# A change to a kernel

A Trainium2 kernel in raw Bass. Each change is traced through the code before it is run; then its result is given, and at the end why.

## The inputs

The reference program's inputs, by name, type and shape:

~~~text
L0_attn_a_x: float32 [16, 512, 256]
L0_attn_a_Wq: float32 [256, 256]
L0_attn_a_bq: float32 [256]
L0_attn_a_Wk: float32 [256, 256]
L0_attn_a_bk: float32 [256]
L0_attn_a_Wv: float32 [256, 256]
L0_attn_a_bv: float32 [256]
L0_attn_a_phase_bias: float32 [256]
L0_attn_b_hormone_vectors: float32 [2, 64]
L0_attn_b_norm_w: float32 [256]
L0_attn_b_in_proj_w: float32 [256, 1024]
L0_attn_b_conv_w: float32 [512, 4]
L0_attn_b_conv_b: float32 [512]
L0_attn_b_x_proj_w: float32 [512, 96]
L0_attn_b_dt_proj_w: float32 [64, 512]
L0_attn_b_dt_proj_b: float32 [512]
L0_attn_b_A_log: float32 [512, 16]
L0_attn_b_D: float32 [512]
L0_attn_b_out_proj_w: float32 [512, 256]
L0_ffn_expert_weights: float32 [2048, 2]
L0_ffn_expert_indices: int32 [2048, 2]
L0_ffn_w1_A: float32 [512, 256]
L0_ffn_w1_B: float32 [512, 1024]
L0_ffn_w2_A: float32 [512, 1024]
L0_ffn_w2_B: float32 [512, 256]
~~~

## The kernel

This version passes the check below. Parts that the changes do not touch are left out, as marked.

~~~python
import concourse.bass as bass
from concourse import mybir
from contextlib import ExitStack
import math
import numpy as np
F32 = mybir.dt.float32
I32 = mybir.dt.int32
F32R = mybir.dt.float32r
ALU = mybir.AluOpType
ACT = mybir.ActivationFunctionType
P = 128
EPS = 1e-5
class Step:
    def __init__(self, base, j, items):
        self.base, self.j, self.items = base, j, items
    def has(self, o):
        return not isinstance(self.base, int) or 0 <= 2 * self.base + self.j + o < self.items
    def reuses(self, o):
        return not isinstance(self.base, int) or 2 * self.base + self.j + o >= 2
    def item(self, o):
        return 2 * self.base + (self.j + o)
    def half(self, o):
        return (self.j + o) % 2
    def turn(self, o):
        return self.base + (self.j + o) // 2
def run_steps(eng, emit, items, ahead, after=0):
    for s in range(-ahead, 2):
        emit(Step(s // 2, s % 2, items))
    pairs = (items - ahead) // 2
    with eng.Fori(1, pairs) as i:
        emit(Step(i, 0, items))
        emit(Step(i, 1, items))
    for s in range(2 * pairs, items + after):
        emit(Step(s // 2, s % 2, items))
def attention(nc, x, wqkT, wvT, bqk, bv, phase, inv_wl, ident, x1):
    NB, S, D = x.shape
    TT, KT = S // P, D // P
    NF = 2 * KT
    MAGIC = 1.5 * 2.0 ** 23
    C1 = 6.28125
    C2 = 2.0 * math.pi - C1
    PI_IN = 3.1415925
    with ExitStack() as ctx:
        def sb(name, shape, dt=F32):
            return ctx.enter_context(nc.sbuf_tensor("a_" + name, shape, dt))
        def sem(name):
            return ctx.enter_context(nc.semaphore("a_" + name))
# ... lines 48 to 79 left out
        ps_t = [ctx.enter_context(nc.psum_tensor(f"a_ps_t{r}", [P, 512], F32)) for r in range(2)]
        ring = [ctx.enter_context(nc.psum_tensor(f"a_ring{r}", [P, 512], F32)) for r in range(2)]
        ps_s = [ctx.enter_context(nc.psum_tensor(f"a_ps_s{r}", [P, 512], F32)) for r in range(2)]
        ps_o = [ctx.enter_context(nc.psum_tensor(f"a_ps_o{r}", [P, 512], F32)) for r in range(2)]
# ... lines 84 to 110 left out
        def rows(t, b):
            return t[bass.ds(b, 1), :, :].rearrange("a (t p) d -> p (a t) d", p=P)
        block = ctx.enter_context(nc.Block())
        @block.sync
        def _(sp):
            sp.dma_start(id_sb[:, :], ident).then_inc(w_loaded, 16)
            sp.dma_start(w_raw[:, :, 0:2 * D], wqkT.rearrange("(k p) e -> p k e", p=P)).then_inc(w_loaded, 16)
            sp.dma_start(w_raw[:, :, 2 * D:3 * D], wvT.rearrange("(k p) e -> p k e", p=P)).then_inc(w_loaded, 16)
            sp.dma_start(b_v[:, :], bv.to_broadcast([P, D])).then_inc(w_loaded, 16)
            sp.dma_start(bqk_c[:, :], bqk).then_inc(w_loaded, 16)
            sp.dma_start(wl_c[:, :], inv_wl).then_inc(w_loaded, 16)
# ... lines 122 to 143 left out
            def emit(st):
                if st.has(3):
                    h = st.half(3)
                    pool.wait_ge(var_done, st.item(3) + 1)
                    nc.gpsimd.tensor_tensor(rstd[h][:, :], var_eps[h][:, :], neg_half[:, :],
                                            ALU.pow).then_inc(rstd_done, 1)
                if st.has(1):
                    h, b = st.half(1), st.item(1)
                    pool.wait_ge(trig_high, 2 * b + 1)
                    nc.gpsimd.tensor_tensor(trig_lo[h][:, 0:NF, :], trig[:, 0:NF, :],
                                            trig_hi[h][:, 0:NF, :].bitcast(F32), ALU.subtract).then_inc(sin_low, 1)
            run_steps(pool, emit, NB, 3)
        @block.vector
        def _(dve):
# ... lines 158 to 168 left out
            def emit(st):
# ... lines 170 to 175 left out
                if st.has(1):
# ... lines 177 to 179 left out
                    for v in range(2):
                        dve.wait_ge(ring_full[v], 3 * b + 3)
                        nc.vector.tensor_tensor(vals[h][:, 2 * v:2 * v + 2, 0:D],
                                                ring[v][:, :].rearrange("p (t d) -> p t d", d=D),
                                                b_v[:, :].unsqueeze(1).to_broadcast([P, 2, D]),
                                                ALU.add).then_inc(ring_free[v], 1)
                    for r in range(2):
# ... lines 187 to 253 left out
        def _(act):
            act.wait_ge(shift_set, 5)
            def emit(st):
# ... lines 257 to 273 left out
                if st.has(1):
# ... lines 275 to 284 left out
                    nc.scalar.activation(trig[:, NF:2 * NF, :], cos_in[:, :, :], ACT.Sin, bias=half_pi[:, 0:1],
                                         scale=-1.0).then_inc(trig_in_used, 1)
                    nc.scalar.activation(trig_hi[h][:, 0:NF, :], trig[:, 0:NF, :], ACT.Copy)\
                        .then_inc(trig_high, 1)
                    act.wait_ge(trig_in_used, 3 * b + 3)
                    nc.scalar.activation(trig_hi[h][:, NF:2 * NF, :], trig[:, NF:2 * NF, :], ACT.Copy)\
                        .then_inc(trig_high, 1)
            run_steps(act, emit, NB, 3)
# ... lines 293 to 296 left out
            def take(st, use):
                r = use % 2
                pe.wait_ge(ring_free[r], 3 * st.item(1) + use // 2)
                return r
# ... lines 301 to 358 left out
AXIS = mybir.AxisListType
ROUTE = {}
def expert_ffn(nc, tag, x, weights, indices, experts, w1aT, w1b, w2aT, w2b, ident):
    D = x.shape[2]
    TOK, TOPK = weights.shape
    ER, FF = w1b.shape
    E = experts.shape[1]
    R = ER // E
    TS = 256
    HS = TS // P
    NT, KT, FT = TOK // P, D // P, FF // P
    NC = TOPK * NT
    MT = (TOK * TOPK + E * (TS - 1)) // TS
    NH = MT * HS
    QF = FT // 2
    MAGIC = 1.5 * 2.0 ** 23
    XR = 4
    YG = 4
    xf = x.rearrange("b s d -> (b s) d")
    first = "slots" not in ROUTE
    if first:
        ROUTE["slots"] = nc.dram_tensor("r_slots", [P, NH], I32, kind="Internal").ap()
        ROUTE["places"] = nc.dram_tensor("r_places", [P, NC], I32, kind="Internal").ap()
        ROUTE["owner"] = nc.dram_tensor("r_owner", [1, MT], I32, kind="Internal").ap()
    held = []
    y_rows = nc.dram_tensor(tag + "y_rows", [MT * TS, D], F32, kind="Internal").ap()
    with ExitStack() as ctx:
        def sb(name, shape, dt=F32):
            return ctx.enter_context(nc.sbuf_tensor(tag + name, shape, dt))
        def sem(name):
            held.append(nc.alloc_semaphore(tag + name))
            return held[-1]
        def psum(name, shape):
            return ctx.enter_context(nc.psum_tensor(tag + name, shape, F32))
# ... lines 393 to 426 left out
        def load_weights(sp):
            for k in range(KT):
                for half in range(2):
                    sp.dma_start(w_1a[:, k, :, half, :],
                                 w1aT[k * P:(k + 1) * P, :].rearrange("p (e r) -> p e r", r=R)).then_inc(w_loaded, 16)
            for half in range(2):
                sp.dma_start(w_1b[half * R:(half + 1) * R, :, :], w1b.rearrange("(e r) f -> r e f", r=R))\
                    .then_inc(up_loaded, 16)
            sp.dma_start(w_2a[:, :, :], w2aT.rearrange("(q p) e -> p q e", p=P)).then_inc(down_loaded, 16)
            for half in range(2):
                sp.dma_start(w_2b[half * R:(half + 1) * R, :, :], w2b.rearrange("(e r) d -> r e d", r=R))\
                    .then_inc(down_loaded, 16)
        if first:
            with ExitStack() as one:
                r_step, r_pairs, r_list, r_stored = (sem(n) for n in ("r_step", "r_pairs", "r_list", "r_stored"))
                def rt(name, shape, dt=F32):
                    return one.enter_context(nc.sbuf_tensor(tag + "r_" + name, shape, dt))
# ... lines 444 to 467 left out
                def _(sp):
                    sp.dma_start(g_i[:, :, :], indices.rearrange("(t p) k -> p t k", p=P)).then_inc(r_loaded, 16)
                    sp.dma_start(ex_sb[:, :], experts).then_inc(r_loaded, 16)
                    sp.dma_start(id_sb[:, :], ident).then_inc(r_loaded, 16)
                    load_weights(sp)
                    sp.wait_ge(r_list, 3)
                    sp.dma_start(ROUTE["slots"], slots[:, :]).then_inc(r_stored, 16)
                    sp.dma_start(ROUTE["places"], places[:, :]).then_inc(r_stored, 16)
                    sp.dma_start(ROUTE["owner"], owner[:, :]).then_inc(r_stored, 16)
                    sp.wait_ge(r_stored, 48)
                @block.vector
                def _(dve):
# ... lines 480 to 489 left out
                    for k in range(TOPK):
                        nc.vector.tensor_tensor(hit[:, k, :, :], ex_sb[:, :].unsqueeze(1).to_broadcast([P, NT, E]),
                                                g_f[:, :, k:k + 1].to_broadcast([P, NT, E]),
                                                ALU.is_equal).then_inc(r_step, 1)
                    dve.wait_ge(r_step, 8)
# ... lines 495 to 524 left out
                    nc.vector.tensor_tensor(place_e[:, :, :], place_e[:, :, :],
                                            base[:, :].unsqueeze(1).to_broadcast([P, NC, E]),
                                            ALU.add).then_inc(r_step, 1)
                    dve.wait_ge(r_step, 20)
# ... lines 529 to 534 left out
                    nc.vector.scalar_tensor_tensor(out=token[:, :], in0=run[:, 0:NT], scalar=float(P),
                                                   in1=ps_t[:, 0, 0:1].to_broadcast([P, NT]), op0=ALU.mult,
                                                   op1=ALU.add).then_inc(r_step, 1)
                    dve.wait_ge(r_step, 22)
# ... lines 539 to 546 left out
                    nc.vector.scalar_tensor_tensor(out=row_lo[:, :], in0=row_hi[:, :], scalar=-float(P),
                                                   in1=place[:, :], op0=ALU.mult, op1=ALU.add).then_inc(r_step, 1)
                    nc.vector.tensor_tensor(is_hi[:, :, :], run[:, 0:NH].unsqueeze(1).to_broadcast([P, NC, NH]),
                                            row_hi[:, :].unsqueeze(2).to_broadcast([P, NC, NH]),
                                            ALU.is_equal).then_inc(r_step, 1)
                    dve.wait_ge(r_step, 28)
                    nc.vector.tensor_tensor(is_lo[:, :, :], run[:, :].unsqueeze(1).to_broadcast([P, NC, P]),
                                            row_lo[:, :].unsqueeze(2).to_broadcast([P, NC, P]),
                                            ALU.is_equal).then_inc(r_step, 1)
                    for k in range(TOPK):
                        part = is_hi[:, k * NT:(k + 1) * NT, :]
                        nc.vector.tensor_tensor(part, part, token[:, :].unsqueeze(2).to_broadcast([P, NT, NH]),
                                                ALU.mult).then_inc(r_step, 1)
                    nc.vector.tensor_tensor(passed[:, :, :], ends[:, :].unsqueeze(1).to_broadcast([P, MT, E]),
                                            run[:, 0:MT].unsqueeze(2).to_broadcast([P, MT, E]),
                                            ALU.is_le).then_inc(r_step, 1)
                    dve.wait_ge(r_step, 32)
# ... lines 564 to 623 left out
            def fetch(j):
                if j >= XR:
                    pool.wait_ge(xn_ready, j - XR + 1)
                for h in range(HS):
                    n = HS * j + h
                    nc.gpsimd.indirect_dma_start(xg[j % XR][:, h, :], None, xf,
                                                 bass.IndirectOffsetOnAxis(slots[:, n:n + 1], 0))\
                        .then_inc(x_got[j % XR], 16)
            def power(j):
                r = j % 2
                pool.wait_ge(eps_added, j + 1)
                if j >= 2:
                    pool.wait_ge(xn_ready, j - 1)
                nc.gpsimd.tensor_tensor(rstd[r][:, :], var_eps[r][:, :], neg_half[:, :], ALU.pow).then_inc(rstd_done, 1)
            def stage(j):
                e = pool.value_load(owner[0:1, j:j + 1], min_val=0, max_val=E - 1)
                if j >= 2:
                    pool.wait_ge(a_full, j - 1)
                nc.gpsimd.tensor_copy(s_1a[j % 2][:, :, :],
                                      w_1a[:, :, bass.ds(e, 1), :, :].rearrange("p k a h r -> p k (a h r)"))\
                    .then_inc(s_ranked, 1)
                if j >= 2:
                    pool.wait_ge(down_done, 2 * j - 2)
                nc.gpsimd.tensor_copy(s_2a[j % 2][:, :, :], w_2a[:, :, bass.ds(e * R, R)]).then_inc(s_downed, 1)
# ... lines 648 to 688 left out
            def normalise(j):
                r = j % 2
                dve.wait_ge(rstd_done, j + 1)
                if j >= 2:
                    dve.wait_ge(xT_full, j - 1)
                for h in range(HS):
                    ins = nc.vector.tensor_scalar(xn[r][:, h, :], xg[j % XR][:, h, :], mv[r][:, h, 0:1],
                                                  rstd[r][:, h:h + 1], ALU.subtract, ALU.mult)
                ins.then_inc(xn_ready, 1)
            def turned(j):
                dve.wait_ge(xT_full, j + 1)
                if j >= 2:
                    dve.wait_ge(a_full, j - 1)
                nc.vector.tensor_copy(xT[j % 2][:, :, :], ps_t[:, :, :]).then_inc(xT_ready, 1)
            def low(j):
                dve.wait_ge(a_high, j + 1)
                half = a_split[j % 2][R:P, :]
                nc.vector.tensor_tensor(half, ps_a[R:P, j % 2, :], half.bitcast(F32), ALU.subtract)\
                    .then_inc(a_ready, 1)
            def ranks_out(j):
                dve.wait_ge(down_done, 2 * j + 2)
                if j >= 2:
                    dve.wait_ge(y_full, j - 1)
                nc.vector.tensor_copy(c_sb[j % 2][:, :], ps_c[:, j % 2, :]).then_inc(c_ready, 1)
            def split(j):
                e = dve.value_load(owner[0:1, j:j + 1], min_val=0, max_val=E - 1)
                dve.wait_ge(s_high, j + 1)
                if j >= 2:
                    dve.wait_ge(up_done, 2 * j - 2)
                nc.vector.tensor_tensor(s_lo[j % 2][:, :], w_1b[:, bass.ds(e, 1), :].rearrange("p a f -> p (a f)"),
                                        s_hi[j % 2][:, :].bitcast(F32), ALU.subtract).then_inc(s_split, 1)
# ... lines 720 to 751 left out
        def _(act):
            def high(j):
                act.wait_ge(a_full, j + 1)
                if j >= 2:
                    act.wait_ge(up_done, 2 * j - 2)
                nc.scalar.activation(a_split[j % 2][:, :], ps_a[:, j % 2, :], ACT.Copy).then_inc(a_high, 1)
            def bend(j, q):
                act.wait_ge(up_done, 2 * j + q + 1)
                if j:
                    act.wait_ge(down_done, 2 * j + q - 1)
                nc.scalar.activation(hid[q][:, :, :], ps_up[q][:, :, :], ACT.Gelu).then_inc(gelu_done, 1)
            def y_out(j):
                act.wait_ge(y_full, j + 1)
                if j >= 2:
                    act.wait_ge(y_stored[j % 2], 16 * (j // 2))
                nc.scalar.activation(y_sb[j % 2][:, :, :], ps_y[:, :, :], ACT.Copy).then_inc(y_ready, 1)
            def split(j):
                e = act.value_load(owner[0:1, j:j + 1], min_val=0, max_val=E - 1)
                if j >= 2:
                    act.wait_ge(up_done, 2 * j - 2)
                nc.scalar.activation(s_hi[j % 2][:, :], w_1b[:, bass.ds(e, 1), :].rearrange("p a f -> p (a f)"),
                                     ACT.Copy).then_inc(s_high, 1)
            if not first:
                act.wait_ge(r_loaded, 64)
# ... lines 776 to 793 left out
            def turn(j):
                pe.wait_ge(xn_ready, j + 1)
                if j:
                    pe.wait_ge(xT_ready, j)
                for k in range(KT):
                    for h in range(HS):
                        ins = nc.tensor.transpose(ps_t[:, k, h * P:(h + 1) * P], xn[j % 2][:, h, k * P:(k + 1) * P],
                                                  id_sb[:, :])
                ins.then_inc(xT_full, 1)
            def ranks(j):
                pe.wait_ge(s_ranked, j + 1)
                pe.wait_ge(xT_ready, j + 1)
                if j >= 2:
                    pe.wait_ge(a_ready, j - 1)
                for k in range(KT):
                    ins = nc.tensor.matmul(ps_a[:, j % 2, :],
                                           s_1a[j % 2][:, k, :],
                                           xT[j % 2][:, k, :], start=(k == 0), stop=(k == KT - 1))
                ins.then_inc(a_full, 1)
# ... lines 813 to 838 left out
            def back(j):
                e = pe.value_load(owner[0:1, j:j + 1], min_val=0, max_val=E - 1)
                pe.wait_ge(c_ready, j + 1)
                if j:
                    pe.wait_ge(y_ready, j)
                for h in range(HS):
                    ins = nc.tensor.matmul(ps_y[:, h, :], c_sb[j % 2][:, h * P:(h + 1) * P],
                                           w_2b[:, bass.ds(e, 1), :].rearrange("p a d -> p (a d)"),
                                           start=True, stop=True)
                ins.then_inc(y_full, 1)
# ... lines 849 to 867 left out
def mamba(nc, x_in, out, w_in, conv_w, conv_b, norm_w, w_x, w_dt, b_dt, a_log, d_skip, w_out,
          pick_bc, sum_n, ident):
    NB, S, D = x_in.shape
    DI = w_out.shape[0]
    K = conv_w.shape[2]
    R = w_dt.shape[0]
    RX = w_x.shape[1]
    N = (RX - R) // 2
    TT, KT, CT = S // P, D // P, DI // P
    CH, Q = 32, P // 32
    G = N // Q
    NP = N // 2
    UN = CT * NP
    PAD = K - 1
    RING = 4
    SR = 2
    TURNS = {
        0: [("T", 0, 1), ("T", 1, 1)],
        1: [("DT", 3, 0), ("U", 0, 1)],
        2: [("U", 1, 1)],
        3: [("Y", 3, -1), ("V", 0, 1)],
        4: [("V", 1, 1)],
        5: [("U", 2, 1), ("O", 0, -1)],
        6: [("U", 3, 1), ("O", 1, -1), ("DU", 3, 0)],
        7: [("V", 2, 1)],
        8: [("V", 3, 1)],
# ... lines 894 to 898 left out
        14: [("B", 0, 1)],
        15: [("DT", 0, 1)],
        18: [("DT", 1, 1)],
        19: [("Y", 1, 0)],
        20: [("DU", 0, 1)],
        22: [("DT", 2, 1)],
        24: [("DU", 1, 1)],
        27: [("Y", 2, 0)],
        28: [("DU", 2, 1)],
    }
    order = [turn for i in sorted(TURNS) for turn in TURNS[i]]
    BANK = {(kind, k): n % 2 for n, (kind, k, _) in enumerate(order)}
    BEFORE = {(kind, k): order[n - 2] if n >= 2 else (*order[n - 2][:2], order[n - 2][2] - 1)
              for n, (kind, k, _) in enumerate(order)}
    assert len(order) % 2 == 0
    with ExitStack() as ctx:
        def sb(name, shape, dt=F32):
            return ctx.enter_context(nc.sbuf_tensor("m_" + name, shape, dt))
        def sem(name):
            return ctx.enter_context(nc.semaphore("m_" + name))
        def psum(name, shape):
            return ctx.enter_context(nc.psum_tensor("m_" + name, shape, F32))
        win = sb("win", [P, KT, 2 * DI])
        wx = sb("wx", [P, CT, RX])
        wdt = sb("wdt", [RX + 1, DI])
        wout = sb("wout", [P, CT, D])
        cw = sb("cw", [P, CT, K])
        cb = sb("cb", [P, CT])
        tap = sb("tap", [P, CT, K, P])
        nw = sb("nw", [P, KT])
        dsk = sb("dsk", [P, CT])
        aneg = sb("aneg", [P, CT, N])
        id_sb = sb("ident", [P, P])
        neg_half = sb("neg_half", [P, TT])
        minus = sb("minus", [P, TT])
        eps = sb("eps", [P, TT])
        xin = sb("xin", [P, TT, D])
        xw = sb("xw", [P, TT, D])
        stats = sb("stats", [P, TT, 6])
        mv = sb("mv", [P, TT, 2])
        rstd = sb("rstd", [P, TT])
        rrms = sb("rrms", [P, TT])
        res_scale = sb("res_scale", [P, TT])
        res_shift = sb("res_shift", [P, TT])
        h_scale = sb("h_scale", [P, TT])
        h_shift = sb("h_shift", [P, TT])
        hT = sb("hT", [P, KT, S])
        up = sb("up", [P, 2, PAD + S])
        xd = sb("xd", [RX + 1, S])
        bt = [sb(f"bt{h}", [P, N, TT]) for h in range(2)]
        sp_a = sb("sp_a", [P, S])
        sp_e = sb("sp_e", [P, S])
        sp_l = sb("sp_l", [P, S])
        dt_sb = sb("dt", [P, CT, S])
        du_sb = sb("du", [P, 2, S])
        duT = sb("duT", [P, CT, TT, P])
        u_sb = [sb(f"u{h}", [P, CT, S]) for h in range(2)]
        z_sb = [sb(f"z{h}", [P, CT, S]) for h in range(2)]
        bdiag = sb("bdiag", [P, NP // 2, 2 * TT, P])
        duB = sb("duB", [P, SR, 2, TT, P])
        c_all = sb("c_all", [P, NP, 2, S])
        decay = sb("decay", [P, RING, 2, S])
        state = sb("state", [P, RING, 2, S])
        y_sb = sb("y", [P, TT, P])
        ps_d = [psum(f"ps_d{r}", [P, 2, S]) for r in range(2)]
        ps_y = psum("ps_y", [P, TT, P])
        ps_i = psum("ps_i", [P, S])
        ps_f = [psum(f"ps_f{r}", [P, S]) for r in range(2)]
        c_rows = nc.dram_tensor("m_c_rows", [N, S], F32, kind="Internal").ap()
        w_loaded = sem("w_loaded")
        set_up = sem("set_up")
        consts_set = sem("consts_set")
        a_ready = sem("a_ready")
        a_neg = sem("a_neg")
        id_ready = sem("id_ready")
        xin_loaded = sem("xin_loaded")
        mv_done = sem("mv_done")
        norm_step = sem("norm_step")
        norm_ready = sem("norm_ready")
        res_made = sem("res_made")
        res_stored = sem("res_stored")
        xh_ready = sem("xh_ready")
        t_full, hT_ready = sem("t_full"), sem("hT_ready")
        u_full, up_ready = sem("u_full"), sem("up_ready")
        v_full, u_ready = sem("v_full"), sem("u_ready")
        z_full, z_ready = sem("z_full"), sem("z_ready")
        x_full, xd_ready = sem("x_full"), sem("xd_ready")
        b_full, bt_ready = sem("b_full"), sem("bt_ready")
        dt_full, dt_part = sem("dt_full"), sem("dt_part")
        du_full, duT_ready = sem("du_full"), sem("duT_ready")
        y_full, gated = sem("y_full"), sem("gated")
        o_full, o_added = sem("o_full"), sem("o_added")
        skipped = sem("skipped")
        sp_abs, sp_exp, sp_sum, sp_log, sp_back = (sem(n) for n in ("sp_abs", "sp_exp", "sp_sum", "sp_log", "sp_back"))
        sp_fix, dt_ready = sem("sp_fix"), sem("dt_ready")
        du_ready = sem("du_ready")
        c_stored = sem("c_stored")
        c_loaded = [sem(f"c_loaded{n}") for n in range(NP)]
        b_ready = sem("b_ready")
        scaled = sem("scaled")
        decay_ready = sem("decay_ready")
        drive_full = sem("drive_full")
        scanned = sem("scanned")
        weighed = sem("weighed")
        summed = sem("summed")
        y_out = sem("y_out")
        res_back = sem("res_back")
        stored = sem("stored")
        NW = 12 + DI // CH
        OVER = {"T": (hT_ready, KT), "U": (up_ready, CT), "V": (u_ready, CT), "Z": (z_ready, CT),
                "X": (xd_ready, 1), "B": (bt_ready, 1), "DT": (dt_part, CT), "DU": (duT_ready, CT),
                "Y": (gated, CT), "O": (o_added, 2)}
        def rows(t, b):
            return t[bass.ds(b, 1), :, :].rearrange("a (t p) d -> p (a t) d", p=P)
        def f_bank(kind, k):
            return ps_f[BANK[kind, k]]
        block = ctx.enter_context(nc.Block())
        @block.sync
        def _(sp):
            for dst, src in ((id_sb[:, :], ident), (win[:, :, :], w_in.rearrange("(k p) e -> p k e", p=P)),
                             (wx[:, :, :], w_x.rearrange("(k p) e -> p k e", p=P)),
                             (wdt[0:R, :], w_dt), (wout[:, :, :], w_out.rearrange("(k p) e -> p k e", p=P)),
                             (cw[:, :, :], conv_w), (cb[:, :], conv_b), (nw[:, :], norm_w),
                             (dsk[:, :], d_skip)):
                sp.dma_start(dst, src).then_inc(w_loaded, 16)
            for c in range(CT):
                sp.dma_start(wdt[RX:RX + 1, c * P:(c + 1) * P], b_dt[:, c:c + 1].rearrange("p c -> c p"),
                             allow_slow_non_contiguous=True).then_inc(w_loaded, 16)
            for blk in range(DI // CH):
                p0 = CH * (blk % Q)
                for q in range(Q):
                    sp.dma_start(aneg[p0:p0 + CH, blk // Q, G * q:G * q + G],
                                 a_log[:, blk, :].rearrange("(c q) g -> c q g", q=Q)[:, q, :]).then_inc(w_loaded, 16)
            def count(v):
                return v if isinstance(v, int) else sp.snap(v)
            def c_pair(st, o, n):
                b = st.item(o)
                if st.has(o - 1):
                    sp.wait_ge(weighed, UN * b - NP + n + 1)
                sp.dma_start(c_all[:, n, :, :], c_rows[2 * n:2 * n + 2, :].partition_broadcast(P))\
                    .then_inc(c_loaded[n], 16)
            def emit(st):
                if st.has(0):
                    c_pair(st, 0, NP - 2)
                if st.has(-1):
                    b = st.item(-1)
                    if st.has(1):
                        sp.wait_ge(res_stored, 16 * b + 48)
                    sp.dma_start(xw[:, :, :], rows(out, b)).then_inc(res_back, 16)
                if st.has(0):
                    c_pair(st, 0, NP - 1)
                if st.has(2):
                    b = st.item(2)
                    if st.has(1):
                        sp.wait_ge(t_full, KT * b)
                    sp.dma_start(xin[:, :, :], rows(x_in, b)).then_inc(xin_loaded, 16)
                if st.has(-1):
                    b = st.item(-1)
                    sp.wait_ge(o_added, 2 * b + 2)
                    sp.dma_start(rows(out, b), xw[:, :, :]).then_inc(stored, 16)
                if st.has(1):
                    b = st.item(1)
                    sp.wait_ge(xd_ready, b + 1)
                    for q in range(Q):
                        sp.dma_start(c_rows[G * q:G * q + G, :], xd[bass.ds(R + N + q, G, step=Q), :])\
                            .then_inc(c_stored, 16)
                if st.has(2):
                    b = st.item(2)
                    sp.wait_ge(res_made, b + 1)
                    sp.dma_start(rows(out, b), xw[:, :, :]).then_inc(res_stored, 16)
                if st.has(1):
# ... lines 1070 to 1079 left out
        def _(pool):
# ... lines 1081 to 1104 left out
            def finish_dt(st, o, k):
# ... lines 1106 to 1110 left out
                pool.wait_ge(sp_fix, n + 1)
                pool.wait_ge(dt_part, n + 1)
                nc.gpsimd.tensor_tensor(dt_sb[:, k, :], dt_sb[:, k, :], sp_l[:, :], ALU.add).then_inc(dt_ready, 1)
                pool.wait_ge(dt_ready, n + 1)
# ... lines 1115 to 1122 left out
                        pool.wait_ge(scanned, UN * b + i + 1)
                        if i < NP:
                            pool.wait_ge(c_loaded[n], 16 * (b + 1))
                        s = state[:, i % RING, :, :]
                        nc.gpsimd.tensor_tensor(s, s, c_all[:, n, :, :], ALU.mult).then_inc(weighed, 1)
                    if i == 3 and st.has(0):
                        finish_dt(st, 0, 3)
                    if i in (17, 20, 24) and st.has(1):
                        finish_dt(st, 1, (17, 20, 24).index(i))
                    if i == 15 and st.has(2):
                        norm(st)
            run_steps(pool, emit, NB, 2, 1)
        @block.vector
        def _(dve):
            dve.wait_ge(w_loaded, 16 * (9 + CT + Q * (DI // CH)))
            nc.vector.memset(neg_half[:, :], -0.5).then_inc(consts_set, 1)
            nc.vector.memset(minus[:, :], -1.0).then_inc(consts_set, 1)
            nc.vector.memset(eps[:, :], EPS).then_inc(consts_set, 1)
            nc.vector.memset(wdt[R:RX, :], 0.0).then_inc(set_up, 1)
            nc.vector.memset(xd[RX:RX + 1, :], 1.0).then_inc(set_up, 1)
            nc.vector.memset(up[:, :, 0:PAD], 0.0).then_inc(set_up, 1)
            nc.vector.memset(decay[:, :, :, 0:1], 0.0).then_inc(set_up, 1)
            for c in range(CT):
                for k in range(K):
                    nc.vector.tensor_scalar(tap[:, c, k, :], id_sb[:, :], cw[:, c, k:k + 1], None,
                                            ALU.mult).then_inc(set_up, 1)
            nc.vector.tensor_copy(ps_i[:, 0:P], id_sb[:, :]).then_inc(id_ready, 1)
            dve.wait_ge(id_ready, 1)
            dve.wait_ge(a_ready, 1)
            nc.vector.tensor_scalar(aneg[:, :, :], aneg[:, :, :], -1.0, None, ALU.mult).then_inc(a_neg, 1)
            def dt_relu(st, o, k):
                b = st.item(o)
                n = CT * b + k
                dve.wait_ge(sp_exp, n + 1)
                if st.has(o - 1):
                    dve.wait_ge(decay_ready, UN * b - UN + NP * (k + 1))
                nc.vector.scalar_tensor_tensor(out=dt_sb[:, k, :], in0=f_bank("DT", k)[:, :], scalar=0.0,
                                               in1=sp_e[:, :], op0=ALU.max, op1=ALU.add).then_inc(dt_part, 1)
            def y_read(st, o, c):
                b = st.item(o)
                dve.wait_ge(summed, UN * b + NP * (c + 1))
                if c or st.has(o - 1):
                    dve.wait_ge(y_full, CT * b + c)
                nc.vector.tensor_copy(y_sb[:, :, :], ps_y[:, :, :]).then_inc(y_out, 1)
            def gate(st, o, c):
                h, b = st.half(o), st.item(o)
                n = CT * b + c
                f = f_bank("Y", c)
                dve.wait_ge(y_full, n + 1)
                nc.vector.scalar_tensor_tensor(out=f[:, :], in0=u_sb[h][:, c, :], scalar=dsk[:, c:c + 1],
                                               in1=f[:, :], op0=ALU.mult, op1=ALU.add).then_inc(skipped, 1)
                dve.wait_ge(skipped, n + 1)
                dve.wait_ge(z_ready, n + 1)
                nc.vector.tensor_tensor(z_sb[h][:, c, :], f[:, :], z_sb[h][:, c, :], ALU.mult).then_inc(gated, 1)
            def scale(st, o, i):
                h, b = st.half(o), st.item(o)
                c, n, r = i // NP, i % NP, i // 2 % SR
                if n == 0:
                    dve.wait_ge(duT_ready, CT * b + c + 1)
                if i == 0:
                    dve.wait_ge(bt_ready, b + 1)
                if i >= 2 * SR or st.has(o - 1):
                    dve.wait_ge(drive_full, UN * b + i - 2 * SR + 1)
                nc.vector.tensor_tensor(duB[:, r, :, :, :], duT[:, c, :, :].unsqueeze(1).to_broadcast([P, 2, TT, P]),
                                        bt[h][:, 2 * n:2 * n + 2, :].unsqueeze(3).to_broadcast([P, 2, TT, P]),
                                        ALU.mult).then_inc(scaled, 1)
            def diagonal(st, o, n):
                h, b = st.half(o), st.item(o)
                dve.wait_ge(bt_ready, b + 1)
                if st.has(o - 1):
                    dve.wait_ge(drive_full, UN * b - NP + n + 1)
                nc.vector.tensor_tensor(bdiag[:, n // 2, :, :], ps_i[:, 0:P].unsqueeze(1).to_broadcast([P, 2 * TT, P]),
                                        bt[h][:, 2 * n:2 * n + 2, :].rearrange("p n t -> p (n t)").unsqueeze(2)
                                        .to_broadcast([P, 2 * TT, P]), ALU.mult).then_inc(b_ready, 1)
            def emit(st):
                for i in range(UN):
                    if st.has(0):
                        g = UN * st.item(0) + i
                        r = i % RING
                        dve.wait_ge(decay_ready, g + 1)
                        dve.wait_ge(drive_full, g + 1)
                        if i >= RING or st.has(-1):
                            dve.wait_ge(summed, g - RING + 1)
                        nc.vector.tensor_tensor_scan(state[:, r, :, :].rearrange("p n t -> p (n t)"),
                                                     decay[:, r, :, :].rearrange("p n t -> p (n t)"),
                                                     ps_d[i % 2][:, :, :].rearrange("p n t -> p (n t)"), 0.0,
                                                     ALU.mult, ALU.add).then_inc(scanned, 1)
                    if i % 2 and i + 3 < UN and st.has(0):
                        scale(st, 0, i + 3)
                    if i % 2 and i + 3 >= UN and st.has(1):
                        scale(st, 1, i + 3 - UN)
                    if i == 1 and st.has(-1):
                        y_read(st, -1, 3)
                    if i in (9, 17, 25) and st.has(0):
                        y_read(st, 0, (i - 9) // 8)
                    if i == 0 and st.has(0):
                        diagonal(st, 0, NP - 1)
                    if i == 2 and st.has(0):
                        dt_relu(st, 0, 3)
                    if i == 4 and st.has(-1):
                        gate(st, -1, 3)
                    if i in (6, 7) and st.has(-1):
                        b, v = st.item(-1), i - 6
                        dve.wait_ge(res_back, 16 * (b + 1))
                        dve.wait_ge(o_full, 2 * b + v + 1)
                        nc.vector.tensor_tensor(xw[:, 2 * v:2 * v + 2, :], xw[:, 2 * v:2 * v + 2, :],
                                                f_bank("O", v)[:, :].rearrange("p (t d) -> p t d", d=D),
                                                ALU.add).then_inc(o_added, 1)
                    if i in (12, 20, 28) and st.has(0):
                        gate(st, 0, (i - 12) // 8)
                    if i == 14 and st.has(2):
                        b = st.item(2)
                        dve.wait_ge(xin_loaded, 16 * (b + 1))
                        if st.has(1):
                            dve.wait_ge(norm_ready, 4 * b)
                        for t in range(TT):
                            nc.vector.bn_stats(stats[:, t, :], xin[:, t, :])
                        dve.drain()
                        for t in range(TT):
                            ins = nc.vector.bn_aggr(mv[:, t, :], stats[:, t, :])
                        ins.then_inc(mv_done, 1)
                    if i in (17, 20, 24) and st.has(1):
                        dt_relu(st, 1, (17, 20, 24).index(i))
                    if i in (26, 28, 30) and st.has(1):
                        diagonal(st, 1, i - 25)
            run_steps(dve, emit, NB, 2, 1)
        @block.scalar
        def _(act):
            act.wait_ge(w_loaded, 16 * (9 + CT + Q * (DI // CH)))
            nc.scalar.preload_act_table_set("exp_and_others")
            nc.scalar.activation(aneg[:, :, :], aneg[:, :, :], ACT.Exp).then_inc(a_ready, 1)
            act.wait_ge(a_neg, 1)
            act.wait_ge(set_up, 4)
            def decays(st, o, i):
                b = st.item(o)
                c, r = i // NP, i % RING
                if i % NP == 0:
                    act.wait_ge(dt_ready, CT * b + c + 1)
                if i >= RING or st.has(o - 1):
                    act.wait_ge(scanned, UN * b + i - RING + 1)
                for j in range(2):
                    n = 2 * (i % NP) + j
                    ins = nc.scalar.activation(decay[:, r, j, 1:S], dt_sb[:, c, 1:S], ACT.Exp,
                                               scale=aneg[:, c, n:n + 1])
                ins.then_inc(decay_ready, 1)
            def softplus(st, o, k):
                b = st.item(o)
                n = CT * b + k
                f = f_bank("DT", k)
                act.wait_ge(dt_full, n + 1)
                if k or st.has(o - 1):
                    act.wait_ge(dt_ready, n)
                nc.scalar.activation(sp_a[:, :], f[:, :], ACT.Abs).then_inc(sp_abs, 1)
                act.wait_ge(sp_abs, n + 1)
                nc.scalar.activation(sp_e[:, :], sp_a[:, :], ACT.Exp, scale=-1.0).then_inc(sp_exp, 1)
                act.wait_ge(sp_exp, n + 1)
                nc.scalar.activation(sp_a[:, :], sp_e[:, :], ACT.Identity, bias=1.0).then_inc(sp_sum, 1)
                act.wait_ge(sp_sum, n + 1)
                nc.scalar.activation(sp_l[:, :], sp_a[:, :], ACT.Ln).then_inc(sp_log, 1)
                nc.scalar.preload_act_table_set("exp_and_others")
                nc.scalar.activation(sp_a[:, :], sp_a[:, :], ACT.Identity, bias=-1.0).then_inc(sp_back, 1)
            def to_duT(st, o, c):
                b = st.item(o)
                act.wait_ge(du_full, CT * b + c + 1)
                if st.has(o - 1):
                    act.wait_ge(drive_full, UN * b - UN + NP * (c + 1))
                nc.scalar.activation(duT[:, c, :, :].rearrange("p t d -> p (t d)"), f_bank("DU", c)[:, :],
                                     ACT.Copy).then_inc(duT_ready, 1)
            def silu(st, dst, kind, full, done, pair):
                h, b = st.half(1), st.item(1)
                for c in pair:
                    act.wait_ge(full, CT * b + c + 1)
                    if st.reuses(1) and kind == "V":
                        act.wait_ge(gated, CT * (b - 2) + c + 1)
                    if st.reuses(1) and kind == "Z" and c == pair[0]:
                        act.wait_ge(o_full, 2 * (b - 1))
                    bias = cb[:, c:c + 1] if kind == "V" else 0.0
                    nc.scalar.activation(dst[h][:, c, :], f_bank(kind, c)[:, :], ACT.Silu,
                                         bias=bias).then_inc(done, 1)
                nc.scalar.preload_act_table_set("exp_and_others")
            def emit(st):
                for i in range(UN):
                    if i < UN - 2 and st.has(0):
                        decays(st, 0, i + 2)
                    if i >= UN - 2 and st.has(1):
                        decays(st, 1, i + 2 - UN)
                    if i == 0 and st.has(1):
                        h, b = st.half(1), st.item(1)
                        for k in range(KT):
                            act.wait_ge(t_full, KT * b + k + 1)
                            if k == 0 and st.has(0):
                                act.wait_ge(z_full, CT * b)
                            nc.scalar.activation(hT[:, k, :], f_bank("T", k)[:, :], ACT.Copy,
                                                 scale=nw[:, k:k + 1]).then_inc(hT_ready, 1)
                    if i == 1 and st.has(0):
                        softplus(st, 0, 3)
                    if i in (1, 2, 5, 6) and st.has(1):
                        b, c = st.item(1), (1, 2, 5, 6).index(i)
                        act.wait_ge(u_full, CT * b + c + 1)
                        if c >= 2:
                            act.wait_ge(v_full, CT * b + c - 1)
                        elif st.has(0):
                            act.wait_ge(v_full, CT * (b - 1) + c + 3)
                        nc.scalar.activation(up[:, c % 2, PAD:PAD + S], f_bank("U", c)[:, :],
                                             ACT.Copy).then_inc(up_ready, 1)
                    if i in (4, 8) and st.has(1):
                        silu(st, u_sb, "V", v_full, u_ready, (0, 1) if i == 4 else (2, 3))
                    if i in (10, 13) and st.has(1):
                        silu(st, z_sb, "Z", z_full, z_ready, (0, 1) if i == 10 else (2, 3))
                    if i == 6 and st.has(0):
                        to_duT(st, 0, 3)
                    if i == 11 and st.has(1):
                        b = st.item(1)
                        act.wait_ge(x_full, b + 1)
                        if st.has(0):
                            act.wait_ge(c_stored, 16 * Q * b)
                            act.wait_ge(weighed, UN * b - UN + NP)
                            act.wait_ge(dt_full, CT * b)
                        nc.scalar.activation(xd[0:RX, :], f_bank("X", 0)[0:RX, :], ACT.Copy).then_inc(xd_ready, 1)
                    if i == 14 and st.has(1):
                        b = st.item(1)
                        act.wait_ge(b_full, b + 1)
                        if st.reuses(1):
                            act.wait_ge(b_ready, NP // 2 * (b - 1))
                            act.wait_ge(scaled, UN // 2 * (b - 1))
                        f = f_bank("B", 0)[:, 0:TT * RX].rearrange("p (t r) -> p r t", r=RX)[:, R:R + N, :]
                        nc.scalar.activation(bt[st.half(1)][:, :, :].rearrange("p (q g) t -> p q g t", q=Q),
                                             f.rearrange("p (g q) t -> p q g t", q=Q), ACT.Copy).then_inc(bt_ready, 1)
                    if i in (16, 19, 23) and st.has(1):
                        softplus(st, 1, (16, 19, 23).index(i))
                    if i in (21, 25, 29) and st.has(1):
                        to_duT(st, 1, (i - 21) // 4)
                    if i == 17 and st.has(2):
                        b = st.item(2)
                        act.wait_ge(norm_ready, 4 * (b + 1))
                        if st.has(-1):
                            act.wait_ge(stored, 16 * (b - 2))
                        if st.has(1):
                            act.wait_ge(res_stored, 16 * b)
                        for t in range(TT):
                            ins = nc.scalar.activation(xw[:, t, :], xin[:, t, :], ACT.Identity,
                                                       scale=res_scale[:, t:t + 1], bias=res_shift[:, t:t + 1])
                        ins.then_inc(res_made, 1)
                    if i == 19 and st.has(2):
                        for t in range(TT):
                            nc.scalar.activation(xin[:, t, :], xin[:, t, :], ACT.Identity,
                                                 scale=h_scale[:, t:t + 1], bias=h_shift[:, t:t + 1])\
                                .then_inc(xh_ready, 1)
            run_steps(act, emit, NB, 2, 1)
        @block.tensor
        def _(pe):
            pe.wait_ge(w_loaded, 16 * (9 + CT + Q * (DI // CH)))
            pe.wait_ge(set_up, 4 + CT * K)
            def take(st, kind, k):
                before, j, o = BEFORE[kind, k]
                if st.has(o):
                    over, per = OVER[before]
                    pe.wait_ge(over, per * st.item(o) + j + 1)
                return f_bank(kind, k)
            def project_in(st, o, kind, c, e, full):
                f = take(st, kind, c)
                pe.wait_ge(hT_ready, KT * (st.item(o) + 1))
                for k in range(KT):
                    ins = nc.tensor.matmul(f[:, :], win[:, k, e * P:(e + 1) * P], hT[:, k, :],
                                           start=(k == 0), stop=(k == KT - 1))
                ins.then_inc(full, 1)
            def turn(st, kind, k, o):
                if not st.has(o):
                    return
                h, b = st.half(o), st.item(o)
                if kind == "U":
                    project_in(st, o, "U", k, k, u_full)
                if kind == "Z":
                    project_in(st, o, "Z", k, CT + k, z_full)
                if kind == "T":
                    f = take(st, kind, k)
                    pe.wait_ge(xh_ready, TT * (b + 1))
                    for t in range(TT):
                        ins = nc.tensor.transpose(f[:, t * P:(t + 1) * P], xin[:, t, k * P:(k + 1) * P], id_sb[:, :])
                    ins.then_inc(t_full, 1)
                if kind == "V":
                    f = take(st, kind, k)
                    pe.wait_ge(up_ready, CT * b + k + 1)
                    for s in range(K):
                        ins = nc.tensor.matmul(f[:, :], tap[:, k, s, :], up[:, k % 2, s:s + S],
                                               start=(s == 0), stop=(s == K - 1))
                    ins.then_inc(v_full, 1)
                if kind == "X":
# ... lines 1411 to 1416 left out
                if kind == "B":
                    f = take(st, kind, k)
                    pe.wait_ge(xd_ready, b + 1)
                    for t in range(TT):
                        ins = nc.tensor.transpose(f[:, t * RX:(t + 1) * RX], xd[0:RX, t * P:(t + 1) * P],
                                                  id_sb[0:RX, 0:RX])
                    ins.then_inc(b_full, 1)
                if kind == "DT":
                    f = take(st, kind, k)
                    pe.wait_ge(xd_ready, b + 1)
                    nc.tensor.matmul(f[:, :], wdt[:, k * P:(k + 1) * P], xd[:, :], start=True,
                                     stop=True).then_inc(dt_full, 1)
                if kind == "DU":
                    f = take(st, kind, k)
                    pe.wait_ge(du_ready, CT * b + k + 1)
# ... lines 1432 to 1450 left out
            def drive(st, o, i):
                b = st.item(o)
                c, n = i // NP, i % NP
                if n == 0:
                    pe.wait_ge(duT_ready, CT * b + c + 1)
                if n % 2 == 0:
                    pe.wait_ge(scaled, UN // 2 * b + i // 2 + 1)
# ... lines 1458 to 1470 left out
            def add_up(st, o, i):
                b = st.item(o)
                c, n = i // NP, i % NP
                pe.wait_ge(weighed, UN * b + i + 1)
                if n == 0 and (c or st.has(o - 1)):
                    pe.wait_ge(y_out, CT * b + c)
                for j in range(2):
                    for t in range(TT):
                        ins = nc.tensor.matmul(ps_y[:, t, :], state[:, i % RING, j, t * P:(t + 1) * P], id_sb[:, :],
                                               start=(n == 0 and j == 0 and t == 0), stop=(n == NP - 1 and j == 1),
                                               is_transpose=True, skip_group_check=True)
                ins.then_inc(summed, 1)
            def emit(st):
                for i in range(UN):
                    if i < UN - 1 and st.has(0):
                        drive(st, 0, i + 1)
                    if i == UN - 1 and st.has(1):
                        drive(st, 1, 0)
                    if i >= 2 and st.has(0):
                        add_up(st, 0, i - 2)
                    if i < 2 and st.has(-1):
                        add_up(st, -1, UN + i - 2)
                    for kind, k, o in TURNS.get(i, ()):
                        turn(st, kind, k, o)
            run_steps(pe, emit, NB, 2, 1)
def _transposed(a):
    return np.swapaxes(a, -1, -2)
def _columns(v):
    return v.reshape(-1, P).T
def kernel(**inputs):
# ... lines 1501 to 1503 left out
    NB, S, D = x.shape
# ... lines 1505 to 1509 left out
    DI, N = m["A_log"].shape
    R, CH, E = m["dt_proj_w"].shape[0], 32, 8
    Q = P // CH
    G = N // Q
# ... lines 1514 to 1517 left out
    lay = {
# ... lines 1519 to 1526 left out
        "experts": np.tile(np.arange(E, dtype=np.float32), (P, 1)),
# ... lines 1528 to 1548 left out
    for name, v in lay.items():
        arrays[name] = np.ascontiguousarray(v)
        ap[name] = nc.dram_tensor(name, v.shape, mybir.dt.from_np(v.dtype), kind="ExternalInput").ap()
    out = nc.dram_tensor("out", x.shape, F32, kind="ExternalOutput").ap()
    x1 = nc.dram_tensor("x1", x.shape, F32, kind="Internal").ap()
# ... lines 1554 to 1563 left out
~~~

## The check

Each version is built for the chip and then run in the instruction-level simulator with its race detector on. The run must end, and the outputs must be finite and agree with the reference within bounds. A version can fail by a data race, a semaphore race, a deadlock, NaN or inf, wrong values, a read of memory that it has not written, or a refusal by the build. The simulator fills memory that was never written with NaN and refuses most reads of bytes that still belong to an earlier tile.

## Change 1, to the kernel above

~~~diff
--- before.py
+++ after.py
@@ -964,6 +964,7 @@
         ps_y = psum("ps_y", [P, TT, P])
         ps_i = psum("ps_i", [P, S])
         ps_f = [psum(f"ps_f{r}", [P, S]) for r in range(2)]
+        ps_bt = [ps_i[:, P + h * N * TT:P + (h + 1) * N * TT].rearrange("p (n t) -> p n t", t=TT) for h in range(2)]
         c_rows = nc.dram_tensor("m_c_rows", [N, S], F32, kind="Internal").ap()
         w_loaded = sem("w_loaded")
         set_up = sem("set_up")
@@ -983,7 +984,7 @@
         v_full, u_ready = sem("v_full"), sem("u_ready")
         z_full, z_ready = sem("z_full"), sem("z_ready")
         x_full, xd_ready = sem("x_full"), sem("xd_ready")
-        b_full, bt_ready = sem("b_full"), sem("bt_ready")
+        b_full, bt_ready, bt_put = sem("b_full"), sem("bt_ready"), sem("bt_put")
         dt_full, dt_part = sem("dt_full"), sem("dt_part")
         du_full, duT_ready = sem("du_full"), sem("duT_ready")
         y_full, gated = sem("y_full"), sem("gated")
@@ -1006,7 +1007,7 @@
         stored = sem("stored")
         NW = 12 + DI // CH
         OVER = {"T": (hT_ready, KT), "U": (up_ready, CT), "V": (u_ready, CT), "Z": (z_ready, CT),
-                "X": (xd_ready, 1), "B": (bt_ready, 1), "DT": (dt_part, CT), "DU": (duT_ready, CT),
+                "X": (xd_ready, 1), "B": (bt_put, 1), "DT": (dt_part, CT), "DU": (duT_ready, CT),
                 "Y": (gated, CT), "O": (o_added, 2)}
         def rows(t, b):
             return t[bass.ds(b, 1), :, :].rearrange("a (t p) d -> p (a t) d", p=P)
@@ -1180,11 +1181,11 @@
                 if n == 0:
                     dve.wait_ge(duT_ready, CT * b + c + 1)
                 if i == 0:
-                    dve.wait_ge(bt_ready, b + 1)
+                    dve.wait_ge(bt_put, b + 1)
                 if i >= 2 * SR or st.has(o - 1):
                     dve.wait_ge(drive_full, UN * b + i - 2 * SR + 1)
                 nc.vector.tensor_tensor(duB[:, r, :, :, :], duT[:, c, :, :].unsqueeze(1).to_broadcast([P, 2, TT, P]),
-                                        bt[h][:, 2 * n:2 * n + 2, :].unsqueeze(3).to_broadcast([P, 2, TT, P]),
+                                        ps_bt[h][:, 2 * n:2 * n + 2, :].unsqueeze(3).to_broadcast([P, 2, TT, P]),
                                         ALU.mult).then_inc(scaled, 1)
             def diagonal(st, o, n):
                 h, b = st.half(o), st.item(o)
@@ -1346,8 +1347,11 @@
                             act.wait_ge(b_ready, NP // 2 * (b - 1))
                             act.wait_ge(scaled, UN // 2 * (b - 1))
                         f = f_bank("B", 0)[:, 0:TT * RX].rearrange("p (t r) -> p r t", r=RX)[:, R:R + N, :]
-                        nc.scalar.activation(bt[st.half(1)][:, :, :].rearrange("p (q g) t -> p q g t", q=Q),
-                                             f.rearrange("p (g q) t -> p q g t", q=Q), ACT.Copy).then_inc(bt_ready, 1)
+                        f = f.rearrange("p (g q) t -> p q g t", q=Q)
+                        nc.scalar.activation(bt[st.half(1)][:, :, :].rearrange("p (q g) t -> p q g t", q=Q), f,
+                                             ACT.Copy).then_inc(bt_ready, 1)
+                        nc.scalar.activation(ps_bt[st.half(1)].rearrange("p (q g) t -> p q g t", q=Q), f,
+                                             ACT.Copy).then_inc(bt_put, 1)
                     if i in (16, 19, 23) and st.has(1):
                         softplus(st, 1, (16, 19, 23).index(i))
                     if i in (21, 25, 29) and st.has(1):
~~~

### Trace

1. The hunks, in order.
 - New `ps_bt`: two `[P, N, TT]` views over columns of `ps_i` past `P`. No new tensor, same PSUM bank as `ps_i[:, 0:P]`.
 - New semaphore `bt_put`.
 - `OVER["B"]` becomes `(bt_put, 1)`: what PE waits for before reusing the f bank after a B turn.
 - `scale`: its `i == 0` wait goes from `bt_ready` to `bt_put`, and operand two from `bt[h]` (SBUF) to `ps_bt[h]` (PSUM).
 - ScalarE at `i == 14`: the copy into `bt` stays with `bt_ready`; a second copy of the same `f` goes into `ps_bt[half(1)]` with `bt_put`.

2. Sizes. `TURNS` and the index tuples (`(i - 9) // 8`, pairs `(0, 1)` and `(2, 3)`) give CT=4 and NP=8, so N=16 and UN=32. `y_sb` is `[P, TT, P]` and copies whole from `ps_y`; `TT = S // P`. With four row tiles, S=512 and N*TT=64. Half 0 is columns 128 to 191, half 1 is 192 to 255. Both fit in 512 fp32 columns, one 2 KiB bank. The identity in 0 to 127 is not overlapped, and PSUM use does not grow.

3. Is each operand legal? `scale` reads `duT` from SBUF and `ps_bt` from PSUM, writing `duB` in SBUF. The Trainium skill's page on PSUM permits one PSUM tensor input per VectorE instruction, and this is one. `diagonal` reads `ps_i` from PSUM and still `bt` from SBUF, which is why `bt` is kept. The new ScalarE copy reads an f bank and writes fp32 to PSUM; a 4-byte write is legal. `[p, q, g, t]` on both sides has Q by G by TT elements. Closed.

4. Are the bytes written before the first read? Item 0 gets its B turn at step s=-1, where `st.has(1)` holds. ScalarE does the `bt` copy, then the `ps_bt[0]` copy, so `bt_put` becomes 1. The first `scale(st, 1, 0)` comes on VectorE at i=29 of that step (29+3-32=0), waits `bt_put >= 1`, and reads half 0. Later scales of the item follow on the same queue without another wait. Item 1 uses half 1 and needs `bt_put >= 2`. Closed by `dve.wait_ge(bt_put, b + 1)`.

5. Can half h be overwritten while the item two earlier still reads it? There are 16 scales per item: odd i from 1 to 27 give 14 with operand 0, and 29 and 31 give two for the next item. For item 2 ScalarE waits `scaled >= UN // 2 * (b - 1)` = 16, all of item 0. For item 3 it is 32. So those bytes are protected. `bt` is protected by `b_ready >= 4 * (b - 1)`, four diagonals (n=1, 3, 5, 7) per item. Closed.

6. Is the f bank freed correctly? The turn reusing B's bank waits `bt_put >= item + 1`, incremented by the second of two reads of `f` on ScalarE. The Trainium skill calls the ScalarE queue strict FIFO, and the increment sits on the last reader, so the `bt` copy has finished too. One increment per item matches `per` = 1. No wait cycle arises, since the second copy has no wait of its own. Closed.

7. The remaining question is the bank. Before the change, the printed code touches `ps_i` on VectorE only: the set-up copy and `diagonal`. Now ScalarE writes columns 128 to 255 of that bank while VectorE reads it in `scale` and `diagonal`. Bytes differ by half, but the Trainium skill's PSUM page says two engines on one bank and quadrant at once collide even at different addresses, and asks for guarding by bank. All 128 partitions are used by both. So is each ScalarE write ordered against every VectorE access to the bank?

8. The set-up copy `ps_i[:, 0:P]` increments `id_ready`; VectorE waits for it, then makes `a_neg`, for which ScalarE waits. Ordered. At s=-1 no item-0 scale exists before i=29, and the diagonals come at i=26. VectorE reaches those after `dt_relu` at i=17, which waits on `sp_exp` from ScalarE's softplus at i=16, behind the i=14 copies. Ordered.

9. Take step s=0: ScalarE writes `ps_bt[1]` for item 1 at i=14. Its own lower bounds are:
 - `decays(st, 0, 16)` waits `scanned >= 13`, so VectorE has finished scan 12.
 - `act.wait_ge(b_full, 2)`: PE transposes B at i=14, after `drive(st, 0, 15)`, which waits `scaled >= 8`. That covers operand indices 0 through 14, the last issued by VectorE at i=11.
 - `st.reuses(1)` is false for item 1 where the step base is an integer, and in any case the `scaled` threshold is 16*(1-1) = 0.
 None of these includes the ninth scale, operand index 16, which VectorE issues at i=13, right after scan 13.

10. Does something hold that ninth scale back until the copy is done? It waits `drive_full >= 32*0 + 16 - 4 + 1` = 13. Scan 13 before it needs `decay_ready >= 14`, from ScalarE at i=11, and `drive_full >= 14`, from PE at i=12. All are met before ScalarE reaches its i=14 B copy. The scale for index 18 at VectorE i=15 needs scan 15 first, with `decay_ready >= 16`, produced by ScalarE at i=13; it is free as well. Omitted parts of `drive` could add PE waits, but the drive after the B turn is `drive(st, 0, 16)`, and that is the one which consumes this scale.

11. Is there an order the other way through other turns? At PE i=14, `add_up(st, 0, 12)` waits `weighed >= 13`, hence scan 12 only. `xd_ready` comes from ScalarE at i=11. The turn before B in its bank is among the omitted `TURNS` lines, but `OVER` lists its possible waits. One on a VectorE semaphore (`dt_part`, `gated`, `o_added`) points to work that would have to lie after i=13; the printed VectorE order puts `gate` at i=12 and `dt_relu` at i=17. A wait on the i=17 `dt_relu` before B would need ScalarE's i=16 softplus, after the B copy, so it cannot serve. Nothing orders the ninth scale before the write.

12. The overlap is concrete: `scale` reads `ps_bt[0]` over 2*4*128 = 1024 elements per partition, about a microsecond on a 0.96 GHz engine, while ScalarE writes `ps_bt[1]` in the same bank. The middle trip repeats it: item b+1 waits `scaled >= 16*b`, and item b's scale 8 (zero-based) is the 16*b+9th. For the last item the same step shape holds; after it `st.has(1)` ends the writes.

13. The riskier items of bytes, counts and legality close in steps 3 to 6. What stays is a ScalarE write and a VectorE read in one bank and all four quadrants with no semaphore between them, from item 1 on. Distinct columns make wrong values unlikely if the bank were ignored, but the check counts a bank conflict as a data race. The forecast is a failure by that conflict; the doubt is whether it is reported when only the columns, not the bank, are disjoint.

Verdict before the run: it fails with a data race (chance of passing: 21 in 100).

### Result

The version failed with a data race.

~~~text
PsumBankConflict: PSUM bank conflict (core 0): Activation WRITE(m_ps_i) and the earlier DVE READ(m_ps_i) both use PSUM bank 5, partitions 0-31, and nothing orders them: the earlier instruction is DVE instruction #943 and engine Activation is only synchronized with DVE instructions through #931.
Prior Instruction I-8035 : DVE TensorTensor wait:S[m_drive_full]>=15 out=[dt.float32@m_duB_set+1024:[[2048, 128], [1, 1024]]] in=[dt.float32@m_duT_set+1024:[[2048, 128], [0, 2], [1, 512]], dt.float32@m_ps_i_set+144:[[512, 128], [1, 8], [0, 128]]] op=AluOpType.mult  update:S[m_scaled]++1
Current Instruction I-9772 : ACT Activation out=[dt.float32@m_ps_i_set+192:[[512, 128], [1, 64]]] in=[dt.float32@m_ps_f1_set+64:[[512, 128], [1, 4], [4, 4], [96, 4]], 0, 1, 0] func=ActivationFunctionType.Copy  update:S[m_bt_put]++1
~~~

## Trying a fix

Steps 9 to 11 found this fault. DVE #943, waiting `m_drive_full` >= 15 and reading +144, is item 0's scale 18, step 10's second case; Activation, ordered only through #931, writes half 1 at +192. The repair moves the `ps_bt` copy to VectorE.

~~~diff
--- before.py
+++ after.py
@@ -1008,5 +1008,5 @@
         NW = 12 + DI // CH
         OVER = {"T": (hT_ready, KT), "U": (up_ready, CT), "V": (u_ready, CT), "Z": (z_ready, CT),
-                "X": (xd_ready, 1), "B": (bt_put, 1), "DT": (dt_part, CT), "DU": (duT_ready, CT),
+                "X": (xd_ready, 1), "B": (bt_ready, 1), "DT": (dt_part, CT), "DU": (duT_ready, CT),
                 "Y": (gated, CT), "O": (o_added, 2)}
         def rows(t, b):
@@ -1245,4 +1245,8 @@
                     if i in (17, 20, 24) and st.has(1):
                         dt_relu(st, 1, (17, 20, 24).index(i))
+                    if i == 26 and st.has(1):
+                        h, b = st.half(1), st.item(1)
+                        dve.wait_ge(bt_ready, b + 1)
+                        nc.vector.tensor_copy(ps_bt[h], bt[h][:, :, :]).then_inc(bt_put, 1)
                     if i in (26, 28, 30) and st.has(1):
                         diagonal(st, 1, i - 25)
@@ -1351,6 +1355,4 @@
                         nc.scalar.activation(bt[st.half(1)][:, :, :].rearrange("p (q g) t -> p q g t", q=Q), f,
                                              ACT.Copy).then_inc(bt_ready, 1)
-                        nc.scalar.activation(ps_bt[st.half(1)].rearrange("p (q g) t -> p q g t", q=Q), f,
-                                             ACT.Copy).then_inc(bt_put, 1)
                     if i in (16, 19, 23) and st.has(1):
                         softplus(st, 1, (16, 19, 23).index(i))
~~~

Only VectorE then touches `ps_i` in the printed code. The copy waits `bt_ready`, as the `diagonal` behind it does, and `bt_put` precedes the first `scale` at i=29. Earlier readers of the half are finished through `drive_full`; `scaled` still protects `bt`. `OVER["B"]` must return to `bt_ready`, or PE would wait for i=26 too early. Left-out uses of the bank are the small remaining risk, so passing is likely. Chance of passing: 91 in 100.

The patched version passed the check.

The pass bears out that with `ps_bt` filled by VectorE the conflict is gone. The patch cures the fault: every printed access to `ps_i` is now on VectorE, in one queue. It gives up filling `ps_bt` on ScalarE straight from the f bank; VectorE carries an extra copy at i=26 and reads `bt` for it. The `OVER["B"]` line was not tested alone, and the patched version was not run on a chip.

## Why change 1 failed

The Trainium skill's PSUM page gives the rule: different engines must be ordered per bank and quadrant, reads as well as writes, even at disjoint columns. ScalarE's `scaled` wait guards only the half being reused. Before the change `scale` read `bt` in SBUF, where no bank is shared, and the printed accesses to `ps_i` were all VectorE's. By the same page a chip is harmed too when the two accesses meet in time: `PSUM_COLLISION`, status 1004, and mostly wrong data for the reader (not run).

The trace in hindsight. The forecast was right. Steps 7, 9 and 10 decided it. Step 9 errs in "`drive(st, 0, 15)`, which waits `scaled >= 8`": 15 % 8 = 7 is odd, so that call has no such wait; `drive(st, 0, 14)`, issued at PE i=13, waits for 8. The bound, indices 0 through 14, stands. The trace centred on operand index 16; the message names index 18. Index 16 is unordered too: counted back from #943 in the printed VectorE order, it is #932, past #931. Step 11 rested on left-out `TURNS` lines, and step 10 allowed for left-out `drive` lines; the message settles that they do not order the named pair. Step 13's doubt is settled: disjoint columns of one bank are reported.

To carry over. When a change moves a buffer into spare columns of an existing PSUM bank, list every engine that touches that bank and check each cross-engine pair for ordering by bank and quadrant, since guards on the reused half do not cover the other half.
